# A change to a kernel

A Trainium2 kernel in Tile for eight cores. Each change is traced through the code before it is run; then its result is given, and at the end why.

## The inputs

From the reference program:

~~~python
kernel_name = 'mk_macaron_d1_jaxref_r8_bac1ad'
~~~

The reference program's inputs, by name, type and shape, before any split over the cores:

~~~text
L0_attn_x: bfloat16 [8, 256, 128]
L0_attn_norm_w: bfloat16 [128]
L0_attn_Wq: bfloat16 [128, 128]
L0_attn_bq: bfloat16 [128]
L0_attn_Wk: bfloat16 [128, 128]
L0_attn_bk: bfloat16 [128]
L0_attn_Wv: bfloat16 [128, 128]
L0_attn_bv: bfloat16 [128]
L0_attn_Wo: bfloat16 [128, 128]
L0_attn_bo: bfloat16 [128]
L0_ffn_w_gate: bfloat16 [128, 8]
L0_ffn_b_gate: bfloat16 [8]
L0_ffn_W1: bfloat16 [8, 128, 512]
L0_ffn_b1: bfloat16 [8, 512]
L0_ffn_W2: bfloat16 [8, 512, 128]
L0_ffn_b2: bfloat16 [8, 128]
~~~

## The kernel

This version passes the check below. Parts that the changes do not touch are left out, as marked.

~~~python
# ... lines 1 to 5 stand in the diff
BF16 = mybir.dt.bfloat16
ALU = mybir.AluOpType
ACT = mybir.ActivationFunctionType
# ... lines 9 to 34 stand in the diff
    LAT = {"PE": 0.2, "DVE": 0.15, "ACT": 0.16, "POOL": 0.1, "SP": 0.0}
# ... lines 36 to 46 stand in the diff
        for k in writes:
            if k in self.writer:
                o["deps"].add(self.writer[k])
            for r in self.readers.get(k, ()):
                o["deps"].add(r)
        o["deps"].discard(o["n"])
        for k in reads:
            self.readers.setdefault(k, []).append(o["n"])
        for k in writes:
            self.writer[k] = o["n"]
            self.readers[k] = []
        if bank:
            for k in writes[:slots]:
                self.alloc[k] = bank
# ... lines 61 to 136 stand in the diff
        for start, n, eng, dur in plan:
            if eng == "PE":
                while True:
                    rate = 0.00085 if t < cold else 0.00042
                    cols = min(224, int((start - margin - t - 0.016) / rate) // 16 * 16)
                    if cols < 64:
                        break
                    extra.append((t, None, cols, 0.0))
                    t += cols * rate + 0.016
                t = max(t, start + dur)
        return sorted(plan + extra, key=lambda r: (r[0], -1 if r[1] is None else r[1]))
def kernel(tc, ins, outs):
    nc = tc.nc
    out = outs[0]
    x_in = ins["L0_attn_x"]
    es = ExitStack()
    with es:
# ... lines 154 to 157 left out
        pools = {"A": psA, "B": psB, "C": psC}
        P = Plan({"A": 4, "B": 3})
        T = {}
        def S(name, shape, dt=FP32):
            if name in T:
                return T[name]
            T[name] = const.tile(list(shape), dt, name=name)
            return T[name]
        def psum(pool, name, shape, dt=FP32):
            T[name] = pools[pool].tile(list(shape), dt, name=name, tag=pool)
            return T[name]
        idle = psC.tile([128, 512], FP32, name="idle", tag="idle")
        ENG = {"DVE": nc.vector, "ACT": nc.scalar, "POOL": nc.gpsimd}
        def copy(eng, o, i):
            if eng == "ACT":
                nc.scalar.copy(o, i)
            else:
                ENG[eng].tensor_copy(o, i)
        def pe(dur, reads, writes, fn, bank=None, **kw):
            P.op((("PE", dur),), reads, writes, lambda e: fn(), bank, **kw)
        def dve(dur, reads, writes, fn, **kw):
            P.op((("DVE", dur),), reads, writes, lambda e: fn(), **kw)
        def act(dur, reads, writes, fn, **kw):
# ... lines 181 to 193 stand in the diff
        bgb = S("bgb", [128, E], BF16)
        b2r = S("b2r", [E, 128], BF16)
        wqkvo = S("wqkvo", [128, 4, 128], BF16)
        brow = S("brow", [5, 128], BF16)
        nwb = S("nwb", [128, 128], BF16)
        w1d, w2d = ins["L0_ffn_W1"], ins["L0_ffn_W2"]
        def row(nm):
# ... lines 201 to 258 stand in the diff
            nc.tensor.matmul(psg[:], onesb[:], wg[:], start=True, stop=True)
        pe(0.07, ("onesb", "wg"), ("psg",), sums, bank="B")
        dve(0.07, ("psg",), ("sneg",), lambda: nc.vector.tensor_scalar_mul(sneg[:], T["psg"][:], -1.0))
# ... lines 262 to 269 stand in the diff
            nc.gpsimd.affine_select(out=tri[:], in_=tri[:], compare_op=ALU.is_ge, fill=0.0, base=0,
                                    pattern=[[1, 128]], channel_multiplier=-1)
        pool(0.4, (), ("tri",), mk_tri)
        def cut(eng, p):
            if eng == "POOL":
                nc.gpsimd.affine_select(out=p[:], in_=p[:], compare_op=ALU.is_ge, fill=0.0, base=0,
                                        pattern=[[0, 4], [1, 128]], channel_multiplier=-1)
            else:
                nc.vector.tensor_tensor(p[:], p[:], tri[:].unsqueeze(1).to_broadcast([128, 4, 128]), ALU.mult)
# ... lines 279 to 300 stand in the diff
            def tr():
# ... lines 302 to 309 stand in the diff
                copies(0.158, 0.131, (kx,), ("xh" + nm,), lambda: xh[:], lambda: x)
                P.op((("POOL", 0.41), ("DVE", 0.202)), (kx, "xh" + nm), ("xl" + nm,), lambda g: ENG[g].tensor_tensor(
                    xl[:], x, xh[:], ALU.subtract))
                parts = [(xh[:], "xh" + nm), (xl[:], "xl" + nm)]
            n = len(parts)
            xg = S("xg" + nm, [128, n, 128], BF16)
            def trg():
                pq = psum("B", "pq" + nm, [128, n, 128], BF16)
                for k in range(n):
                    nc.tensor.transpose(pq[:, k, :], parts[k][0], ident[:])
            pe(0.07 * n, tuple(k for _, k in parts) + ("ident",), ("pq" + nm,), trg, bank="B")
            copies(0.158 + 0.09 * (n - 1), 0.131 + 0.07 * (n - 1), ("pq" + nm,), ("xg" + nm,), lambda: xg[:], lambda: T["pq" + nm][:])
            def gate():
                pg = psum("B", "pg" + nm, [128, E])
                for k in range(n):
                    nc.tensor.matmul(pg[:], xg[:, k, :], wg[:], start=(k == 0), stop=(k == n - 1))
            pe(0.06 * n, ("xg" + nm, "wg"), ("pg" + nm,), gate, bank="B")
            lc = S("lc" + nm, [128, E])
            lg, mx, ix = S("lg" + nm, [128, E]), S("mx" + nm, [128, 8]), S("ix" + nm, [128, 8], mybir.dt.uint32)
            nmx, se, ex = S("nmx" + nm, [128, 1]), S("se" + nm, [128, 1]), S("ex" + nm, [128, E])
            ixf, hp, w = S("ixf" + nm, [128, 1]), S("hp" + nm, [128, 1]), S("w" + nm, [128, E])
            wb, wT, bias = S("wb" + nm, [128, E], BF16), S("wT" + nm, [E, 128], BF16), S("bias" + nm, [128, 128])
            dve(0.077, ("pg" + nm, "sneg", "mv" + nm), ("lc" + nm,), lambda: nc.vector.scalar_tensor_tensor(
                lc[:], sneg[:], T["mv" + nm][:, 0:1], T["pg" + nm][:], ALU.mult, ALU.add))
            dve(0.077, ("lc" + nm, "r" + nm, "bgb"), ("lg" + nm,), lambda: nc.vector.scalar_tensor_tensor(
                lg[:], lc[:], T["r" + nm][:], bgb[:], ALU.mult, ALU.add))
            dve(0.077, ("lg" + nm,), ("mx" + nm,), lambda: nc.vector.max(mx[:], lg[:]))
            dve(0.07, ("mx" + nm,), ("nmx" + nm,), lambda: nc.vector.tensor_scalar(
                nmx[:], mx[:, 0:1], -1.0, math.log(2.0), ALU.mult, ALU.add))
            act(0.29, ("lg" + nm, "nmx" + nm), ("ex" + nm, "se" + nm), lambda: nc.scalar.activation(
                ex[:], lg[:], ACT.Exp, bias=nmx[:], accum_out=se[:]))
# ... lines 341 to 343 left out
            dve(0.195, ("ixf" + nm, "hp" + nm, "iota8"), ("w" + nm,), lambda: nc.vector.tensor_scalar(
                w[:], iota8[:], ixf[:], hp[:], ALU.is_equal, ALU.mult))
            pool(0.15, ("w" + nm,), ("wb" + nm,), lambda: nc.gpsimd.tensor_copy(wb[:], w[:]))
            def trw():
                pw = psum("B", "pw" + nm, [E, 128], BF16)
                nc.tensor.transpose(pw[:], wb[:], ident[:])
            pe(0.07, ("wb" + nm, "ident"), ("pw" + nm,), trw, bank="B")
            copies(0.158, 0.131, ("pw" + nm,), ("wT" + nm,), lambda: wT[:], lambda: T["pw" + nm][:])
            def mmb():
                pc = psum("B", "pc" + nm, [128, 128])
                nc.tensor.matmul(pc[:], wT[:], b2r[:], start=True, stop=True)
# ... lines 355 to 379 stand in the diff
                dve(0.263, ("py" + q, "w" + nm, ki), (ko,), lambda o=o, q=q, e=e, i=i: nc.vector.scalar_tensor_tensor(
                    o, T["py" + q][:], w[:, e:e + 1], i, ALU.mult, ALU.add))
# ... lines 382 to 406 stand in the diff
                nc.tensor.transpose(pw[:, j, :], wqkvo[:, j, :], ident[:])
        pe(0.3, ("ident",) + tuple("wqkvo%d" % j for j in range(4)), ("pwT",), trq, bank="A")
        def trb():
            pbr = psum("B", "pbr", [128, 6], BF16)
            nc.tensor.transpose(pbr[:, 0:5], brow[:], ident[0:5, 0:5])
        pe(0.1, ("ident",) + tuple("brow%d" % j for j in range(5)), ("pbr",), trb, bank="B")
        bcol, bcolb = S("bcol", [128, 6]), S("bcolb", [128, 6], BF16)
        dve(0.07, ("pbr",), ("bcol",), lambda: nc.vector.tensor_copy(bcol[:, 0:5], T["pbr"][:, 0:5]))
        dve(0.07, ("pbr",), ("bcolb",), lambda: nc.vector.tensor_copy(bcolb[:, 0:5], T["pbr"][:, 0:5]))
# ... lines 416 to 421 stand in the diff
        copies(0.158, 0.131, ("pwT",), ("WTo",), lambda: WT[:, 3, :], lambda: T["pwT"][:, 3, :])
        bob = S("bob", [128, 128])
        def mmbo():
            pbo = psum("B", "pbo", [128, 128])
            nc.tensor.matmul(pbo[:], bcolb[:, 2:3].to_broadcast([128, 128]), WT[:, 3, :], start=True, stop=False)
            nc.tensor.matmul(pbo[:], bcolb[:, 3:4].to_broadcast([128, 128]), ident[:], start=False, stop=True)
# ... lines 428 to 437 stand in the diff
            def trx(s=s):
                pt = psum("B", "ptm" + s, [128, 128], BF16)
                nc.tensor.transpose(pt[:], T["nm" + s][:], ident[:])
            pe(0.07, ("nm" + s, "ident"), ("ptm" + s,), trx, bank="B")
            xcT = S("xcT" + s, [128, 128], BF16)
            copies(0.158, 0.131, ("ptm" + s,), ("xcT" + s,), lambda xcT=xcT: xcT[:], lambda s=s: T["ptm" + s][:])
            def mmqk(s=s, xcT=xcT):
                pk = psum("B", "pk" + s, [128, 2, 128])
                nc.tensor.matmul(pk[:, 0, :], WT[:, 0, :], xcT[:], start=True, stop=True)
                nc.tensor.matmul(pk[:, 1, :], WT[:, 1, :], xcT[:], start=True, stop=True)
            pe(0.14, ("WT", "xcT" + s), ("pk" + s,), mmqk, bank="B")
            def mmv(s=s, xcT=xcT):
# ... lines 450 to 480 stand in the diff
                nc.vector.tensor_reduce(hm[:], ident[:].rearrange("p (h d) -> p h d", d=8), AX.X, ALU.add)
        dve(0.2, ("ident",), ("hm",), mk_hm)
        nrm, top, thr = S("nrm", [H, 2, 2]), S("top", [H, 2]), S("thr", [H, 1])
        one16, over, fl = S("one16", [H, 1]), S("over", [H, 1]), S("fl", [1, 1])
        pool(0.1, (), ("thr",), lambda: nc.gpsimd.memset(thr[:], LIMIT ** 2))
        pool(0.1, (), ("one16",), lambda: nc.gpsimd.memset(one16[:], 1.0))
# ... lines 487 to 499 stand in the diff
        dve(0.07, ("top", "thr"), ("over",), lambda: nc.vector.scalar_tensor_tensor(
            over[:], top[:, 0:1], top[:, 1:2], thr[:], ALU.mult, ALU.is_gt))
        def mmf():
            pf = psum("B", "pf", [1, 1])
            nc.tensor.matmul(pf[:], over[:], one16[:], start=True, stop=True)
        pe(0.2, ("over", "one16"), ("pf",), mmf, bank="B")
        dve(0.07, ("pf",), ("fl",), lambda: nc.vector.tensor_scalar(fl[:], T["pf"][:], 1.0, None, ALU.min))
        def values(t, i):
            if i == 0:
                psum("B", "po%d" % t, [128, H, 9])
            for j in range(4):
                h = 4 * i + j
                for kt in range(t + 1):
                    nc.tensor.matmul(T["po%d" % t][:, h, :], T["P%d%d%d" % (t, i, kt)][:, j, :], T["va%d" % kt][:, h, :],
                                     start=(kt == 0), stop=(kt == t))
        def post(t):
            s = str(t)
            rec, ob, oT = S("rec" + s, [128, H]), S("ob" + s, [128, H, 8], BF16), S("oT" + s, [128, 128], BF16)
            dve(0.165, ("po" + s,), ("rec" + s,), lambda s=s, rec=rec: nc.vector.reciprocal(rec[:], T["po" + s][:, :, 8]))
            dve(0.202, ("po" + s, "rec" + s), ("ob" + s,), lambda s=s, rec=rec, ob=ob: nc.vector.tensor_tensor(
                ob[:], T["po" + s][:, :, 0:8], rec[:].unsqueeze(2).to_broadcast([128, H, 8]), ALU.mult))
            def tro(s=s, ob=ob):
                pt = psum("B", "pto" + s, [128, 128], BF16)
                nc.tensor.transpose(pt[:], ob[:].rearrange("p h d -> p (h d)"), ident[:])
            pe(0.1, ("ob" + s, "ident"), ("pto" + s,), tro, bank="B")
            copies(0.158, 0.131, ("pto" + s,), ("oT" + s,), lambda oT=oT: oT[:], lambda s=s: T["pto" + s][:])
            def mmo(s=s, oT=oT):
                pp = psum("B", "pp" + s, [128, 128])
                nc.tensor.matmul(pp[:], oT[:], WT[:, 3, :], start=True, stop=True)
            pe(0.07, ("oT" + s, "WTo"), ("pp" + s,), mmo, bank="B")
# ... lines 530 to 536 stand in the diff
                    names = [("%d%d%d" % (t, i, kt), slice(32 * i, 32 * i + 32)) for i in (2 * pair, 2 * pair + 1)]
                    def score(t=t, kt=kt, names=names):
# ... lines 539 to 545 stand in the diff
                        if kt == t:
                            P.op((("POOL", 0.58), ("DVE", 0.335)), ("P" + q, "tri"), ("P" + q,), lambda g, q=q: cut(g, T["P" + q]))
            for i in range(4):
                pe(0.11 * (t + 1), tuple("P%d%d%d" % (t, i, kt) for kt in range(t + 1)) + tuple("va%d" % kt for kt in range(t + 1)),
# ... lines 550 to 558 stand in the diff
                if n is None:
                    nc.tensor.matmul(idle[:, 0:eng], zero[:, 0:128], zero[:, 0:eng], start=True, stop=True)
                else:
                    P.ops[n]["fn"](eng)
        fls, fm, fi = S("fls", [1, 8]), S("fm", [1, 1]), S("fi", [1, 1], mybir.dt.int32)
        with tc.collective(replica_groups=[list(range(8))], shared_outs=[fls[:]], sems=1) as cc:
            (recv,) = cc.sems
            cc.remote_dma_broadcast_einops(fls[:].unsqueeze(2), fl[:], remote_sem=recv, repeat="R p f -> S p R f")
# ... lines 567 to 570 left out
        def gather(t, nm):
            every = S("every" + nm, [128, 8, 128], BF16)
            with tc.collective(replica_groups=[list(range(8))], shared_outs=[every[:]], sems=1) as cc:
                (recv,) = cc.sems
                cc.remote_dma_broadcast_einops(every[:], mine[t][:], remote_sem=recv, repeat="R p f -> S p R f")
# ... lines 576 to 579 left out
        with tc.If(unsafe > 0, preferred_fallthrough_block=False):
            P = Plan({})
            for t in range(2):
                for i in range(4):
                    ss, m = [], []
                    rows = slice(32 * i, 32 * i + 32)
                    for kt in range(t + 1):
                        q = "%d%d%d" % (t, i, kt)
                        sc = psum("A", "r" + q, [128, 4, 128])
                        for j in range(4):
                            nc.tensor.matmul(sc[:, j, :], T["qz%d" % t][rows, j, :], T["kT%d" % kt][rows, :], start=True, stop=True)
                        sd = S("sd%d" % kt, [128, 4, 128])
                        nc.vector.tensor_copy(sd[:], sc[:])
                        if kt == t:
                            nc.gpsimd.affine_select(out=sd[:], in_=sd[:], compare_op=ALU.is_ge, fill=-1e30, base=0,
                                                    pattern=[[0, 4], [-1, 128]], channel_multiplier=1)
                        mk = S("rm" + q, [128, 4])
                        nc.vector.tensor_reduce(mk[:], sd[:], AX.X, ALU.max)
                        ss.append(sd)
                        m.append(mk)
                    if t == 1:
                        nc.vector.tensor_tensor(m[0][:], m[0][:], m[1][:], ALU.max)
                    for kt in range(t + 1):
                        q = "%d%d%d" % (t, i, kt)
                        sd, pq = ss[kt], S("pq%d" % kt, [128, 4, 128], BF16)
                        nc.vector.tensor_tensor(sd[:], sd[:], m[0][:].unsqueeze(2).to_broadcast([128, 4, 128]), ALU.subtract)
                        nc.scalar.activation(pq[:], sd[:], ACT.Exp)
                        pp = psum("A", "rp" + q, [128, 4, 128], BF16)
                        for j in range(4):
                            nc.tensor.transpose(pp[:, j, :], pq[:, j, :], ident[:])
                        nc.vector.tensor_copy(T["P" + q][:], pp[:])
# ... lines 611 to 617 stand in the diff
            gather(1, "1")
~~~

## The check

Each version is built for the chip and then run in the instruction-level simulator with its race detector on. The run must end, and the outputs must be finite and agree with the reference within bounds. A version can fail by a data race, a semaphore race, a deadlock, NaN or inf, wrong values, a read of memory that it has not written, or a refusal by the build. The simulator fills memory that was never written with NaN and refuses most reads of bytes that still belong to an earlier tile. Tile gives a tile its slot at its first write; tiles of one tag take their slots in the order in which the code first writes them, while other ready work may be reordered; a deadlock over slots is found when the kernel is built.

## Change 1, to the kernel above

~~~diff
--- before.py
+++ after.py
@@ -1,5 +1,4 @@
 import math
-import re
 from contextlib import ExitStack
 from concourse import mybir
 FP32 = mybir.dt.float32
@@ -9,26 +8,13 @@
 AX = mybir.AxisListType
 E = 8
 H = 16
-NB = 4
+NB = 0
 COLD = 13.6
 LIMIT = 60.0
 MARGIN = 0.03
-AHEAD = (3.0, 0.0, 4.0, 0.0)
 RMS = (1.0 + 1e-6) ** -0.5
-BOOST = {
-    "P0": -7.0, "P1": -65.9, "W1s2": -0.7, "acc.a1": -18.2, "ixb1": -4.9, "kT0": -4.8, "kT1": -0.9, "lca0": -18.9,
-    "lcb1": -29.4, "mva0": -11.0, "mvb1": -44.5, "mxa1": 26.4, "nwc": -6.3, "pca1": -17.0, "ph.a0": -3.5,
-    "ph.b0": -7.3, "ph.b1": -95.9, "pl1": -3.5, "pl2": -35.0, "po1": -20.6, "pqb1": -4.8, "psg": 14.9,
-    "py.a0": -16.2, "py.a1": -25.0, "py.b0": -31.2, "s1": -12.1, "va1": 1.5, "xa0": -8.3, "xa1": 7.4, "xcT0": 9.5,
-}
-def group(k):
-    m = re.match(r"^(ph|h|py|acc)\d([ab]\d)$", k)
-    if m:
-        return m.group(1) + "." + m.group(2)
-    m = re.match(r"^(s|P)(\d)\d\d$", k)
-    if m:
-        return m.group(1) + m.group(2)
-    return k
+ORDER = """
+"""
 def input_shard_spec():
     return {"L0_attn_x": (("core_a", "core_b", "hbm"), None, None)}
 class Plan:
@@ -36,11 +22,9 @@
     def __init__(self, banks):
         self.ops, self.writer, self.readers = [], {}, {}
         self.banks, self.alloc, self.users = banks, {}, {}
-        self.extra = 0.0
-    def op(self, where, reads, writes, fn, bank=None, at=0.0, boost=0.0, slots=1, spare=None):
-        o = dict(where=where, fn=fn, at=at, deps=set(), succ=[], bank=bank, keys=set(reads) | set(writes),
-                 boost=boost + self.extra + BOOST.get(group(writes[0]), 0.0), n=len(self.ops), wr=writes, slots=slots,
-                 spare=self.writer[spare] if spare else None)
+    def op(self, where, reads, writes, fn, bank=None, at=0.0, slots=1):
+        o = dict(where=where, fn=fn, at=at, deps=set(), bank=bank, keys=set(reads) | set(writes),
+                 n=len(self.ops), wr=writes, slots=slots)
         for k in reads:
             if k in self.writer:
                 o["deps"].add(self.writer[k])
@@ -61,76 +45,34 @@
         self.ops.append(o)
         for k in o["keys"]:
             self.users.setdefault(k, []).append(o["n"])
-    def order(self):
-        ops = self.ops
-        for o in ops:
+    def given(self):
+        seq, eng = [], {}
+        for w in ORDER.split() or [str(n) for n in range(len(self.ops))]:
+            n = int(w.rstrip("PDAGS"))
+            seq.append(n)
+            eng[n] = {"P": "PE", "D": "DVE", "A": "ACT", "G": "POOL", "S": "SP"}.get(w[-1], self.ops[n]["where"][0][0])
+        return seq, eng
+    def place(self, seq, eng):
+        ops, free, end, result = self.ops, {e: 0.0 for e in self.LAT}, {}, []
+        last = {b: [None] * n for b, n in self.banks.items()}
+        for n in seq:
+            o, e = ops[n], eng[n]
+            t = max(o["at"], free[e])
             for d in o["deps"]:
-                ops[d]["succ"].append(o["n"])
-        for o in reversed(ops):
-            t = min(w[1] for w in o["where"])
-            lat = self.LAT[o["where"][0][0]]
-            o["path"] = t + max([lat + ops[s]["path"] for s in o["succ"]], default=0.0)
-            o["prio"] = o["path"] + o["boost"]
-        free = {e: 0.0 for e in self.LAT}
-        slots = {b: [0.0] * n for b, n in self.banks.items()}
-        held, left = {}, {k: len(self.users[k]) for k in self.alloc}
-        done, result, wait = {}, [], set(range(len(ops)))
-        ready = [o["n"] for o in ops if not o["deps"]]
-        missing = {o["n"]: len(o["deps"]) for o in ops}
-        while ready:
-            best = None
-            cands = []
-            for n in ready:
-                o = ops[n]
-                t0 = o["at"]
-                if o["bank"]:
-                    if len(slots[o["bank"]]) < o["slots"] + (o["spare"] is not None and o["spare"] not in done):
-                        continue
-                    t0 = max(t0, sorted(slots[o["bank"]])[o["slots"] - 1])
-                for eng, dur in o["where"]:
-                    t = max(t0, free[eng])
-                    for d in o["deps"]:
-                        e2, end = done[d]
-                        t = max(t, end + (self.LAT[e2] if (e2 != eng or eng in ("DVE", "POOL", "ACT")) else 0.0))
-                    cands.append((t, eng, dur, n))
-            assert cands, "no slot"
-            first = {}
-            for t, eng, dur, n in cands:
-                first[eng] = min(first.get(eng, 1e9), t)
-            t_min = min(first.values())
-            pick = [c for c in cands if c[0] <= t_min + 0.03]
-            ends = {}
-            for t, eng, dur, n in cands:
-                if n not in ends or t + dur < ends[n][0]:
-                    ends[n] = (t + dur, eng)
-            good = [c for c in pick if ends[c[3]][1] == c[1]] or None
-            if good is None:
-                pool = [c for c in cands if ends[c[3]][1] == c[1]]
-                tm = min(c[0] for c in pool)
-                good = [c for c in pool if c[0] <= tm + 0.03]
-            t, eng, dur, n = max(good, key=lambda c: (ops[c[3]]["prio"], -c[3]))
-            o = ops[n]
-            if o["bank"]:
-                for k in o["wr"][:o["slots"]]:
-                    slots[o["bank"]].remove(min(slots[o["bank"]]))
-                    held[k] = 0.0
-            free[eng] = t + dur
-            done[n] = (eng, t + dur)
-            result.append((t, n, eng, dur))
-            ready.remove(n)
-            for k in o["keys"]:
-                if k in left:
-                    left[k] -= 1
-                    held[k] = max(held.get(k, 0.0), t + dur + self.LAT[eng])
-                    if left[k] == 0:
-                        slots[self.alloc[k]].append(held[k])
-            for s in o["succ"]:
-                missing[s] -= 1
-                if missing[s] == 0:
-                    ready.append(s)
-        assert len(result) == len(ops), "stuck"
-        self.makespan = max(r[0] + r[3] for r in result)
-        result.sort(key=lambda r: (r[0], r[1]))
+                t = max(t, end[d] + (self.LAT[eng[d]] if eng[d] != e or e in ("DVE", "POOL", "ACT") else 0.0))
+            for k in o["wr"][:o["slots"]] if o["bank"] else ():
+                slot = last[o["bank"]]
+                when = [0.0 if u is None else max((end[m] + (0.0 if eng[m] == "PE" else self.LAT[eng[m]])
+                                                   if m in end else math.inf) for m in self.users[u]) for u in slot]
+                t = max(t, min(when))
+                slot[when.index(min(when))] = k
+            end[n] = t + dict(o["where"])[e]
+            if e != "SP":
+                free[e] = end[n]
+            result.append((t, n, e, dict(o["where"])[e]))
+        assert len(result) == len(ops) and max(end.values()) < math.inf, "stuck"
+        self.makespan = max(end.values())
+        result.sort(key=lambda r: r[0])
         return result
     def with_fill(self, plan, first, cold, margin):
         extra, t = [], first
@@ -181,13 +123,13 @@
             P.op((("ACT", dur),), reads, writes, lambda e: fn(), **kw)
         def pool(dur, reads, writes, fn, **kw):
             P.op((("POOL", dur),), reads, writes, lambda e: fn(), **kw)
-        def at_boost(b):
-            P.extra = b
         def copies(ta, td, reads, writes, o, i, **kw):
             P.op((("DVE", td), ("ACT", ta)), reads, writes, lambda e: copy(e, o(), i()), **kw)
         x0 = S("x0", [128, 2, 128], BF16)
         W1 = S("W1", [128, E, 512], BF16)
-        wl = S("wl", [1, NB, 512], BF16)
+        wl = S("wl", [1, max(NB, 1), 512], BF16)
+        W1s = S("W1s", [128, E, 512], BF16)
+        B8 = S("B8", [E, 512], BF16)
         Wl = S("Wl", [128, max(E - NB, 1), 512], BF16)
         W2 = S("W2", [128, E, 4, 128], BF16)
         wg = S("wg", [128, E], BF16)
@@ -201,58 +143,77 @@
             return ins[nm][:].rearrange("(o e) -> o e", o=1)
         clock = [8.9]
         chan = [9.8]
-        def load(keys, o, i, size, eng="SP"):
+        def load(keys, o, i, size, after=()):
             issue = clock[0]
             clock[0] += 0.38
             chan[0] = max(chan[0], issue + 1.0) + size
-            P.op((("SP", 0.0),), (), tuple("_" + k for k in keys), lambda e: nc.sync.dma_start(out=o, in_=i), at=issue, boost=1000.0 - issue)
+            P.op((("SP", 0.0),), after, tuple("_" + k for k in keys), lambda e: nc.sync.dma_start(out=o, in_=i), at=issue)
             for k in keys:
-                P.op((("SP", 0.0),), ("_" + k,), (k,), lambda e: None, at=chan[0] + 1.0, boost=0.0)
+                P.op((("SP", 0.0),), ("_" + k,), (k,), lambda e: None, at=chan[0] + 1.0)
         def load1(a, b):
-            load(["W1_%d" % e for e in range(a, b)], W1[0:127, a:b, :], w1d[a:b, 0:127, :].rearrange("e d m -> d e m"), 0.395 * (b - a))
+            load(["W1_%d" % e for e in range(a, b)], W1[:, a:b, :], w1d[a:b].rearrange("e d m -> d e m"), 0.395 * (b - a))
         def load2(a, b):
             load(["W2_%d" % e for e in range(a, b)], W2[:, a:b], w2d[a:b].rearrange("e (p t) d -> p e t d", t=4), 0.397 * (b - a))
         load(["x0"], x0[:], x_in[0].rearrange("(t p) d -> p t d", p=128), 0.364)
-        load(["wl"], wl[:], w1d[0:NB, 127, :].unsqueeze(0), 0.02)
-        load1(0, 2)
+        load(["B8"], B8[:], ins["L0_ffn_b1"][:, :], 0.03)
+        load1(0, 1)
         load(["wg"], wg[:], ins["L0_ffn_w_gate"][:, :], 0.06)
-        load(["b1"], W1[127:128, :, :], ins["L0_ffn_b1"][:, :].unsqueeze(0), 0.03)
         load(["bgb"], bgb[:], row("L0_ffn_b_gate").to_broadcast([128, E]), 0.06)
+        load(["b2r"], b2r[:], ins["L0_ffn_b2"][:, :], 0.03)
+        load1(1, 2)
         load2(0, 2)
         load1(2, 4)
         load2(2, 4)
         load1(4, 6)
-        if NB < E:
-            load(["Wl"], Wl[0:127], w1d[NB:E, 127, :].unsqueeze(0).to_broadcast([127, E - NB, 512]), 0.394 * (E - NB))
         load2(4, 6)
         load1(6, 8)
         load2(6, 8)
+        load(["b1"], W1s[127:128, :, :], ins["L0_ffn_b1"][:, :].unsqueeze(0), 0.03)
+        if NB:
+            load(["wl"], wl[:], w1d[0:NB, 127, :].unsqueeze(0), 0.02)
+        def loadl(k):
+            load(["Wl%d" % (k // 4)], Wl[0:127, k - NB:k - NB + 4], w1d[k:k + 4, 127, :].unsqueeze(0).to_broadcast([127, 4, 512]), 0.394 * 4)
+        if NB < 4:
+            loadl(0)
         for j, nm in enumerate(("Wq", "Wk", "Wv", "Wo")):
             load(["wqkvo%d" % j], wqkvo[:, j, :], ins["L0_attn_" + nm][:, :], 0.19)
-        zero = S("zero", [128, 512], BF16)
-        dve(0.3, (), ("zero",), lambda: nc.vector.memset(zero[:], 0.0), boost=99)
+        for j, nm in enumerate(("attn_bq", "attn_bk", "attn_bv", "attn_bo", "attn_norm_w")):
+            load(["brow%d" % j], brow[j:j + 1, :], row("L0_" + nm), 0.02)
+        load(["nwb"], nwb[:], row("L0_attn_norm_w").to_broadcast([128, 128]), 0.1)
+        if NB < 8:
+            loadl(4)
+        zero = S("zero", [128, 224], BF16)
+        nc.vector.memset(zero[:], 0.0)
         mhalf = S("mhalf", [128, 1])
-        dve(0.06, (), ("mhalf",), lambda: nc.vector.memset(mhalf[:], -0.5), boost=98)
+        nc.vector.memset(mhalf[:], -0.5)
         warm = S("warm", [128, 1])
-        act(1.4, ("mhalf",), ("warm",), lambda: nc.scalar.activation(warm[:], mhalf[:], ACT.Exp), boost=99)
+        nc.scalar.activation(warm[:], mhalf[:], ACT.Exp)
         ones = S("ones", [1, 128], BF16)
-        dve(0.15, (), ("ones",), lambda: nc.vector.memset(ones[:], 1.0), boost=97)
-        for k in ("a0", "a1", "b0", "b1"):
+        dve(0.15, (), ("ones",), lambda: nc.vector.memset(ones[:], 1.0))
+        xA = S("xA", [128, 2, 128], BF16)
+        for k in ("b0", "b1"):
             S("xT" + k, [128, 128], BF16)
-            dve(0.15, (), ("xT" + k,), lambda k=k: nc.vector.memset(T["xT" + k][:], 1.0), boost=50)
+            dve(0.15, (), ("xT" + k,), lambda k=k: nc.vector.memset(T["xT" + k][:], 1.0))
         identf = S("identf", [128, 128])
         def mk_identf():
             nc.gpsimd.memset(identf[:], 0.0)
             nc.gpsimd.affine_select(out=identf[:], in_=identf[:], compare_op=ALU.not_equal, fill=1.0, base=0,
                                     pattern=[[-1, 128]], channel_multiplier=1)
-        pool(1.0, (), ("identf",), mk_identf, boost=99)
+        pool(1.0, (), ("identf",), mk_identf)
         iota8 = S("iota8", [128, E])
         pool(0.1, (), ("iota8",), lambda: nc.gpsimd.iota(iota8[:], pattern=[[1, E]], base=0, channel_multiplier=0,
-                                                         allow_small_or_imprecise_dtypes=True), boost=60)
+                                                         allow_small_or_imprecise_dtypes=True))
         ident = S("ident", [128, 128], BF16)
         dve(0.135, ("identf",), ("ident",), lambda: nc.vector.tensor_copy(ident[:], identf[:]))
+        b1c = S("b1c", [128, 4, E])
+        def trb1():
+            pb = psum("B", "pb1", [128, 4, E], BF16)
+            for mt in range(4):
+                nc.tensor.transpose(pb[:, mt, :], B8[:, mt::4], ident[0:E, 0:E])
+        pe(0.3, ("B8", "ident"), ("pb1",), trb1, bank="B")
+        dve(0.1, ("pb1",), ("b1c",), lambda: nc.vector.tensor_copy(b1c[:], T["pb1"][:]))
         onesb = S("onesb", [128, 128], BF16)
-        pool(0.2, (), ("onesb",), lambda: nc.gpsimd.memset(onesb[:], 1.0), boost=55)
+        pool(0.2, (), ("onesb",), lambda: nc.gpsimd.memset(onesb[:], 1.0))
         sneg = S("sneg", [128, E])
         def sums():
             psg = psum("B", "psg", [128, E])
@@ -262,8 +223,6 @@
         jm = S("jm", [128, 4])
         dve(0.2, ("ident",), ("jm",), lambda: nc.vector.tensor_reduce(
             jm[:], ident[:].rearrange("p (i j d) -> p j i d", i=4, j=4), AX.XY, ALU.add))
-        jmb = S("jmb", [128, 4, 128], BF16)
-        pool(0.55, ("jm",), ("jmb",), lambda: nc.gpsimd.tensor_copy(jmb[:], jm[:].unsqueeze(2).to_broadcast([128, 4, 128])))
         tri = S("tri", [128, 128], BF16)
         def mk_tri():
             nc.gpsimd.memset(tri[:], 1.0)
@@ -279,22 +238,32 @@
         for t in range(2):
             S("va%d" % t, [128, H, 9], BF16)
             pool(0.15, (), ("va%d" % t,), lambda t=t: nc.gpsimd.memset(T["va%d" % t][:], 1.0))
-        def gload(key, o, i, at):
-            pool(0.53, (), ("_" + key,), lambda: nc.gpsimd.dma_start(out=o, in_=i), at=at)
-            P.op((("SP", 0.0),), ("_" + key,), (key,), lambda e: None, at=chan[0] + 1.2)
-        gload("b2r", b2r[:], ins["L0_ffn_b2"][:, :], 13.0)
-        for j, nm in enumerate(("attn_bq", "attn_bk", "attn_bv", "attn_bo", "attn_norm_w")):
-            gload("brow%d" % j, brow[j:j + 1, :], row("L0_" + nm), 13.2)
-        gload("nwb", nwb[:], row("L0_attn_norm_w").to_broadcast([128, 128]), 13.4)
         def norm(x, kx, eps, nm, odt, ready=()):
             st, mv, v, r = S("st" + nm, [128, 6]), S("mv" + nm, [128, 2]), S("ve" + nm, [128, 1]), S("r" + nm, [128, 1])
             n = S("n" + nm, [128, 128], odt)
             dve(0.2, (kx,), ("st" + nm,), lambda: nc.vector.bn_stats(out=st[:], in_=x))
             dve(0.075, ("st" + nm,), ("mv" + nm,), lambda: nc.vector.bn_aggr(out=mv[:], in_=st[:]))
             dve(0.07, ("mv" + nm,), ("ve" + nm,), lambda: nc.vector.tensor_scalar(v[:], mv[:, 1:2], eps, None, ALU.add))
-            pool(0.505, ("ve" + nm, "mhalf"), ("r" + nm,), lambda: nc.gpsimd.tensor_tensor(r[:], v[:], mhalf[:], ALU.pow))
+            pool(0.505, ("ve" + nm,), ("r" + nm,), lambda: nc.gpsimd.tensor_tensor(r[:], v[:], mhalf[:], ALU.pow))
             dve(0.256, (kx, "mv" + nm, "r" + nm), ("n" + nm,), lambda: nc.vector.tensor_scalar(
                 n[:], x, mv[:, 0:1], r[:], ALU.subtract, ALU.mult))
+        def hidden(e):
+            h = S("h%da" % e, [128, 4, 256], BF16)
+            for half in range(2):
+                q = "%d%s" % (e, "xy"[half])
+                def up(q=q, half=half):
+                    ph = psum("A", "ph" + q, [128, 2, 256])
+                    for k in range(2):
+                        nc.tensor.matmul(ph[:, k, :], W1[:, e, 2 * half + k::4], xA[:], start=True, stop=True)
+                pe(0.264, ("W1_%d" % e, "xTa0", "xTa1"), ("ph" + q,), up, bank="A")
+                for k in range(2):
+                    mt = 2 * half + k
+                    def relu(g, q=q, k=k, mt=mt):
+                        if g == "ACT":
+                            nc.scalar.activation(h[:, mt, :], T["ph" + q][:, k, :], ACT.Relu, bias=b1c[:, mt, e:e + 1])
+                        else:
+                            nc.vector.tensor_scalar(h[:, mt, :], T["ph" + q][:, k, :], b1c[:, mt, e:e + 1], 0.0, ALU.add, ALU.max)
+                    P.op((("ACT", 0.295), ("DVE", 0.331)), ("ph" + q, "b1c"), ("h%da%d" % (e, mt),), relu)
         def ffn(x, kx, dst, kd, f, t):
             nm = "%s%d" % (f, t)
             norm(x, kx, 1e-5, nm, BF16)
@@ -302,8 +271,11 @@
                 pt = psum("B", "pt" + nm, [128, 128], BF16)
                 nc.tensor.transpose(pt[:], T["n" + nm][:], ident[:])
             pe(0.07, ("n" + nm, "ident"), ("pt" + nm,), tr, bank="B")
-            xT = T["xT" + nm]
-            copies(0.158, 0.131, ("pt" + nm,), ("xT" + nm,), lambda: xT[0:127, :], lambda: T["pt" + nm][0:127, :])
+            xT = T["xT" + nm] if f == "b" else None
+            if f == "a":
+                copies(0.158, 0.131, ("pt" + nm,), ("xT" + nm,), lambda: xA[:, t, :], lambda: T["pt" + nm][:])
+            else:
+                copies(0.158, 0.131, ("pt" + nm,), ("xT" + nm,), lambda: xT[0:127, :], lambda: T["pt" + nm][0:127, :])
             parts = [(x, kx)]
             if f == "b":
                 xh, xl = S("xh" + nm, [128, 128], BF16), S("xl" + nm, [128, 128], BF16)
@@ -355,25 +327,24 @@
             pe(0.07, ("wT" + nm, "b2r"), ("pc" + nm,), mmb, bank="B")
             copies(0.158, 0.198, ("pc" + nm,), ("bias" + nm,), lambda: bias[:], lambda: T["pc" + nm][:])
             acc = [S("acc%d" % k + nm, [128, 128]) for k in range(2)]
+            yield
             for e in range(E):
                 q = "%d%s" % (e, nm)
-                h = S("h" + q, [128, 4, 128], BF16)
-                def up(e=e, q=q):
-                    ph = psum("A", "ph" + q, [128, 4, 128])
-                    for mt in range(4):
-                        nc.tensor.matmul(ph[:, mt, :], W1[:, e, mt::4], xT[:], start=True, stop=True)
-                def relu(eng, h=h, q=q):
-                    if eng == "ACT":
-                        nc.scalar.activation(h[:], T["ph" + q][:], ACT.Relu)
-                    else:
-                        nc.vector.tensor_scalar(h[:], T["ph" + q][:], 0.0, None, ALU.max)
-                pe(0.27, ("W1s%d" % e, "b1", "xT" + nm), ("ph" + q,), up, bank="A")
-                P.op((("ACT", 0.478),), ("ph" + q,), ("h" + q,), relu)
+                if f == "a":
+                    h, kh = T["h%da" % e][:, :, 128 * t:128 * t + 128], tuple("h%da%d" % (e, mt) for mt in range(4))
+                else:
+                    h, kh = S("h" + q, [128, 4, 128], BF16), ("h" + q,)
+                    def up(e=e, q=q):
+                        ph = psum("A", "ph" + q, [128, 4, 128])
+                        for mt in range(4):
+                            nc.tensor.matmul(ph[:, mt, :], W1s[:, e, mt::4], xT[:], start=True, stop=True)
+                    pe(0.27, ("W1s%d" % e, "b1", "xT" + nm), ("ph" + q,), up, bank="A")
+                    act(0.478, ("ph" + q,), kh, lambda h=h, q=q: nc.scalar.activation(h[:], T["ph" + q][:], ACT.Relu))
                 def down(e=e, q=q, h=h):
                     py = psum("B", "py" + q, [128, 128])
                     for mt in range(4):
                         nc.tensor.matmul(py[:], h[:, mt, :], W2[:, e, mt, :], start=(mt == 0), stop=(mt == 3))
-                pe(0.27, ("h" + q, "W2_%d" % e), ("py" + q,), down, bank="B", spare="w" + nm)
+                pe(0.27, kh + ("W2_%d" % e,), ("py" + q,), down, bank="B")
                 ka = "acc%d" % (e % 2) + nm
                 i, ki = (x, kx) if e == 0 else (bias[:], "bias" + nm) if e == 1 else (acc[e % 2][:], ka)
                 o, ko = (dst, kd) if e == E - 1 else (acc[e % 2][:], ka)
@@ -382,25 +353,29 @@
                 if e == E - 2:
                     dve(0.202, ("acc0" + nm, "acc1" + nm), ("acc1" + nm,), lambda: nc.vector.tensor_tensor(
                         acc[1][:], acc[0][:], acc[1][:], ALU.add))
+                yield
         for e in range(E):
             k = "W1_%d" % e
             if e < NB:
                 def spread(e=e):
                     pl = psum("A", "pl%d" % e, [128, 512])
                     nc.tensor.matmul(pl[:], ones[:], wl[:, e, :], start=True, stop=True)
-                pe(0.43 if e == 0 else 0.22, ("ones", "wl"), ("pl%d" % e,), spread, bank="A", at=0.0 if e == 0 else COLD)
+                pe(0.43, ("ones", "wl"), ("pl%d" % e,), spread, bank="A")
                 dve(0.602, (k, "pl%d" % e), ("W1s%d" % e,), lambda e=e: nc.vector.tensor_tensor(
-                    W1[0:127, e, :], W1[0:127, e, :], T["pl%d" % e][0:127, :], ALU.subtract), at=12.9 if e == 0 else 0.0)
+                    W1s[0:127, e, :], W1[0:127, e, :], T["pl%d" % e][0:127, :], ALU.subtract))
             else:
-                P.op((("DVE", 0.335), ("POOL", 1.45)), (k, "Wl"), ("W1s%d" % e,), lambda g, e=e: ENG[g].tensor_tensor(
-                    W1[0:127, e, :], W1[0:127, e, :], Wl[0:127, e - NB, :], ALU.subtract))
+                P.op((("DVE", 0.335), ("POOL", 1.45)), (k, "Wl%d" % (e // 4)), ("W1s%d" % e,), lambda g, e=e: ENG[g].tensor_tensor(
+                    W1s[0:127, e, :], W1[0:127, e, :], Wl[0:127, e - NB, :], ALU.subtract))
         x1 = [S("x1%d" % t, [128, 128]) for t in range(2)]
         x2 = [S("x2%d" % t, [128, 128]) for t in range(2)]
         mine = [S("mine%d" % t, [128, 128], BF16) for t in range(2)]
-        for t in range(2):
-            at_boost(AHEAD[0] if t == 0 else 0.0)
-            ffn(x0[:, t, :], "x0", x1[t][:], "x1%d" % t, "a", t)
-        at_boost(0.0)
+        rest = [ffn(x0[:, t, :], "x0", x1[t][:], "x1%d" % t, "a", t) for t in range(2)]
+        for r in rest:
+            next(r)
+        for e in range(E):
+            hidden(e)
+            for r in rest:
+                next(r)
         def trq():
             pw = psum("A", "pwT", [128, 4, 128], BF16)
             for j in range(4):
@@ -416,6 +391,9 @@
         nwc, nwr, WT = S("nwc", [128, 1]), S("nwr", [128, 128]), S("WT", [128, 4, 128], BF16)
         dve(0.07, ("bcol",), ("nwc",), lambda: nc.vector.tensor_scalar_mul(nwc[:], bcol[:, 4:5], RMS))
         pool(0.49, ("nwb",), ("nwr",), lambda: nc.gpsimd.tensor_scalar(nwr[:], nwb[:], RMS, None, ALU.mult))
+        bqj, jm8 = S("bqj", [128, 4]), S("jm8", [128, 4])
+        dve(0.07, ("jm",), ("jm8",), lambda: nc.vector.tensor_scalar_mul(jm8[:], jm[:], 8.0 ** -0.5))
+        dve(0.07, ("bcol", "jm8"), ("bqj",), lambda: nc.vector.tensor_scalar_mul(bqj[:], jm8[:], bcol[:, 0:1]))
         bq8 = S("bq8", [128, 1])
         dve(0.07, ("bcol",), ("bq8",), lambda: nc.vector.tensor_scalar_mul(bq8[:], bcol[:, 0:1], 8.0 ** -0.5))
         dve(0.325, ("pwT", "nwc"), ("WT",), lambda: nc.vector.tensor_scalar(WT[:, 0:3, :], T["pwT"][:, 0:3, :], nwc[:], None, ALU.mult))
@@ -428,10 +406,8 @@
         pe(0.14, ("bcolb", "WTo", "ident"), ("pbo",), mmbo, bank="B")
         copies(0.158, 0.198, ("pbo",), ("bob",), lambda: bob[:], lambda: T["pbo"][:])
         for t in range(2):
-            at_boost(AHEAD[1] if t == 0 else 0.0)
             s = str(t)
-            qk = S("qk" + s, [128, 2, 128], BF16)
-            T["qT" + s], T["kT" + s] = qk[:, 0, :], qk[:, 1, :]
+            S("kT" + s, [128, 128], BF16)
             S("qz" + s, [128, 4, 128], BF16)
             S("res" + s, [128, 128])
             norm(x1[t][:], "x1" + s, 1e-11 / (1.0 + 1e-6), "m" + s, BF16)
@@ -450,31 +426,30 @@
                 pv = psum("B", "pv" + s, [128, 128])
                 nc.tensor.matmul(pv[:], xcT[:], WT[:, 2, :], start=True, stop=True)
             pe(0.07, ("WT", "xcT" + s), ("pv" + s,), mmv, bank="B")
-            def mkq(e, s=s):
-                if e == "ACT":
-                    nc.scalar.activation(T["qT" + s], T["pk" + s][:, 0, :], ACT.Identity, bias=bq8[:], scale=8.0 ** -0.5)
-                else:
-                    nc.vector.tensor_scalar(T["qT" + s], T["pk" + s][:, 0, :], bcol[:, 0:1], 8.0 ** -0.5, ALU.add, ALU.mult)
             def mkk(e, s=s):
                 if e == "ACT":
-                    nc.scalar.activation(T["kT" + s], T["pk" + s][:, 1, :], ACT.Identity, bias=bcol[:, 1:2])
+                    nc.scalar.activation(T["kT" + s][:], T["pk" + s][:, 1, :], ACT.Identity, bias=bcol[:, 1:2])
                 else:
-                    nc.vector.tensor_scalar(T["kT" + s], T["pk" + s][:, 1, :], bcol[:, 1:2], None, ALU.add)
-            P.op((("DVE", 0.258), ("ACT", 0.251)), ("pk" + s, "bcol", "bq8"), ("qT" + s,), mkq)
-            P.op((("ACT", 0.251), ("DVE", 0.258)), ("pk" + s, "bcol"), ("kT" + s,), mkk)
-            dve(0.335, ("qT" + s, "jmb"), ("qz" + s,), lambda s=s: nc.vector.tensor_tensor(
-                T["qz" + s][:], T["qT" + s].unsqueeze(1).to_broadcast([128, 4, 128]), jmb[:], ALU.mult))
+                    nc.vector.tensor_scalar(T["kT" + s][:], T["pk" + s][:, 1, :], bcol[:, 1:2], None, ALU.add)
+            def mkq(e, j, s=s):
+                if e == "ACT":
+                    nc.scalar.activation(T["qz" + s][:, j, :], T["pk" + s][:, 0, :], ACT.Identity, bias=bqj[:, j:j + 1], scale=jm8[:, j:j + 1])
+                else:
+                    nc.vector.tensor_scalar(T["qz" + s][:, j, :], T["pk" + s][:, 0, :], jm8[:, j:j + 1], bqj[:, j:j + 1], ALU.mult, ALU.add)
+            for j in range(4):
+                P.op((("DVE", 0.198), ("ACT", 0.2)), ("pk" + s, "jm8", "bqj"), ("qz%s%d" % (s, j),), lambda e, j=j, mkq=mkq: mkq(e, j))
+            P.op((("ACT", 0.2), ("DVE", 0.198)), ("pk" + s, "bcol"), ("kT" + s,), mkk)
             copies(0.158, 0.198, ("pv" + s,), ("va" + s,), lambda s=s: T["va" + s][:, :, 0:8],
                    lambda s=s: T["pv" + s][:].rearrange("p (h d) -> p h d", d=8))
             xa, xb = S("xa" + s, [128, 128]), S("xb" + s, [128, 128])
             P.op((("POOL", 0.763), ("DVE", 0.202)), ("x1" + s, "mvm" + s, "rm" + s), ("xa" + s,), lambda g, s=s, t=t, xa=xa: ENG[g].tensor_scalar(
-                xa[:], x1[t][:], T["mvm" + s][:, 0:1], T["rm" + s][:], ALU.subtract, ALU.mult), boost=-3)
+                xa[:], x1[t][:], T["mvm" + s][:, 0:1], T["rm" + s][:], ALU.subtract, ALU.mult))
             P.op((("POOL", 0.41), ("DVE", 0.202)), ("xa" + s, "nwr"), ("xa" + s,), lambda g, xa=xa: ENG[g].tensor_tensor(
-                xa[:], xa[:], nwr[:], ALU.mult), boost=-3)
+                xa[:], xa[:], nwr[:], ALU.mult))
             P.op((("POOL", 0.41), ("DVE", 0.202)), ("x1" + s, "bob"), ("xb" + s,), lambda g, t=t, xb=xb: ENG[g].tensor_tensor(
-                xb[:], x1[t][:], bob[:], ALU.add), boost=-3)
+                xb[:], x1[t][:], bob[:], ALU.add))
             P.op((("POOL", 0.41), ("DVE", 0.202)), ("xa" + s, "xb" + s), ("res" + s,), lambda g, s=s, xa=xa, xb=xb: ENG[g].tensor_tensor(
-                T["res" + s][:], xa[:], xb[:], ALU.add), boost=-3)
+                T["res" + s][:], xa[:], xb[:], ALU.add))
         hm = S("hm", [128, H], BF16)
         def mk_hm():
             with nc.allow_low_precision(reason="zeros and ones"):
@@ -487,13 +462,14 @@
         for t in range(2):
             s = str(t)
             sq = S("sq" + s, [128, 2, 128], BF16)
-            P.op((("POOL", 0.75), ("ACT", 0.295)), ("qT" + s, "kT" + s), ("sq" + s,), lambda g, s=s, sq=sq: (
-                nc.scalar.activation(sq[:], T["qk" + s][:], ACT.Square) if g == "ACT" else
-                nc.gpsimd.tensor_tensor(sq[:], T["qk" + s][:], T["qk" + s][:], ALU.mult)))
+            act(0.2, ("pk" + s, "bq8"), ("sqq" + s,), lambda s=s, sq=sq: nc.scalar.activation(
+                sq[:, 0, :], T["pk" + s][:, 0, :], ACT.Square, bias=bq8[:], scale=8.0 ** -0.5))
+            act(0.2, ("pk" + s, "bcol"), ("sqk" + s,), lambda s=s, sq=sq: nc.scalar.activation(
+                sq[:, 1, :], T["pk" + s][:, 1, :], ACT.Square, bias=bcol[:, 1:2]))
             def mmn(s=s, sq=sq):
                 pn = psum("B", "pn" + s, [H, 2, 128])
                 nc.tensor.matmul(pn[:], hm[:], sq[:], start=True, stop=True)
-            pe(0.13, ("hm", "sq" + s), ("pn" + s,), mmn, bank="B")
+            pe(0.13, ("hm", "sqq" + s, "sqk" + s), ("pn" + s,), mmn, bank="B")
             dve(0.335, ("pn" + s,), ("nrm" + s,), lambda s=s, t=t: nc.vector.tensor_reduce(
                 nrm[:, t, :], T["pn" + s][:], AX.X, ALU.max))
         dve(0.07, ("nrm0", "nrm1"), ("top",), lambda: nc.vector.tensor_tensor(top[:], nrm[:, 0, :], nrm[:, 1, :], ALU.max))
@@ -530,7 +506,6 @@
             dve(0.202, ("pp" + s, "res" + s), ("x2" + s,), lambda s=s, t=t: nc.vector.tensor_tensor(
                 x2[t][:], T["pp" + s][:], T["res" + s][:], ALU.add))
         for t in range(2):
-            at_boost(AHEAD[2] if t == 0 else 0.0)
             s = str(t)
             for kt in range(t + 1):
                 for pair in range(2):
@@ -539,7 +514,7 @@
                         for q, rows in names:
                             ps = psum("A", "s" + q, [128, 4, 128])
                             nc.tensor.matmul(ps[:], T["kT%d" % kt][rows, :], T["qz%d" % t][rows], start=True, stop=True)
-                    pe(0.43, ("kT%d" % kt, "qz" + s), tuple("s" + q for q, _ in names), score, bank="A", slots=2)
+                    pe(0.43, ("kT%d" % kt,) + tuple("qz%s%d" % (s, j) for j in range(4)), tuple("s" + q for q, _ in names), score, bank="A", slots=2)
                     for q, _ in names:
                         S("P" + q, [128, 4, 128], BF16)
                         act(0.478, ("s" + q,), ("P" + q,), lambda q=q: nc.scalar.activation(T["P" + q][:], T["s" + q][:], ACT.Exp))
@@ -550,9 +525,8 @@
                    ("po" + s,), lambda t=t, i=i: values(t, i), bank="B" if i == 0 else None)
             post(t)
         for t in range(2):
-            at_boost(AHEAD[3] if t == 0 else 0.0)
-            ffn(x2[t][:], "x2%d" % t, mine[t][:], "mine%d" % t, "b", t)
-        plan = P.with_fill(P.order(), 9.3, COLD, MARGIN)
+            list(ffn(x2[t][:], "x2%d" % t, mine[t][:], "mine%d" % t, "b", t))
+        plan = P.with_fill(P.place(*P.given()), 9.3, COLD, MARGIN)
         print("planned", P.makespan)
         with tc.manual_schedule():
             for _, n, eng, dur in plan:
@@ -611,7 +585,7 @@
                     values(t, i)
                 post(t)
             for t in range(2):
-                ffn(x2[t][:], "x2%d" % t, mine[t][:], "mine%d" % t, "b", t)
+                list(ffn(x2[t][:], "x2%d" % t, mine[t][:], "mine%d" % t, "b", t))
             for o in P.ops:
                 o["fn"](o["where"][0][0])
             gather(0, "0")
~~~

### Trace

1. The hunks in order.
   - Header: `re`, `AHEAD`, `BOOST`, `group` go; `NB = 0`; `ORDER` is blank.
   - `Plan`: `order` becomes `given` + `place`; `boost`, `spare`, `extra` leave `op`.
   - Tiles: `wl` is sized `max(NB, 1)`; `W1s`, `B8`, `xA`, `b1c` are new; `zero` is 224 columns.
   - Loads: all go through `nc.sync`; W1 covers 128 rows; b1 goes to `W1s[127:128]` and `B8`; `Wl0`, `Wl1`.
   - Three setup instructions leave the plan; `xTa*` and `jmb` go.
   - `trb1` (tag B), `hidden` (tag A, [128,2,256]), `ffn` as a generator.
   - `bqj`, `jm8`; `qz` written from `pk` directly; `qT` gone; squares read `pk`.
   - Score keys; both `ffn` "b" calls are wrapped in `list`.

2. Scheduler: does an empty `ORDER` work? `"".split()` is an empty list, so the words are "0", "1", and so on. `w[-1]` is a digit, so `.get` returns `where[0][0]`. Program order means every dependency has an entry in `end`. The start satisfies t >= `end[d]`. Only SP ops have zero duration, and ties then sort by n in `with_fill`. Producers are therefore emitted before consumers. Since `free[e]` grows on PE, PE keeps the order of its tile allocations.

3. Can `place` reach infinity? A slot counts as free only when all users of its last tile are in `end`. The users now include the late squares of `pk`, so tag B (3 slots) is counted through attention. For t=0, `ptm0` is finished by its copy, `pk0` takes a slot and stays, and `pv0` is finished by `va0`. For t=1, `ptm1` takes one of two remaining slots and finishes; `pk1` takes one and stays; `pv1` takes the third. Both `pk` tiles plus `pv1` make three. Then `sqq0` and `sqk0` complete the users of `pk0` before `pn0`, and the same happens for t=1 before `pn1`. No infinity arises.

4. Other tag B spans: `pb1`, `psg`, `pt`, `pq`, `pg`, `pw`, `pc`, each `py`, `pbr` and `pbo` are consumed by ops coded immediately after, with at most two alive at once. `po0` lives through four `values` ops and `post`, where `pto0` and `pp0` use the others. Tag A: `hidden` takes two of 4 and its four relus follow; `pwT` ends at `WTo`; a score with `slots=2` takes two, and the second pick sees infinity for the first because its own score is not yet in `end`. The assertion holds, and each new tile is emitted only after the old slot's users. No slot deadlock follows from this order.

5. Generator order: `next(r)` once on each runs the gating part to the first `yield`. For e=0, `hidden(0)` records `h0a0`..`h0a3`, then each generator records its `down` and accumulate. For e=7 the last accumulate to `x1` is recorded before its `yield`. All eight are done, so the unfinished generator omits nothing. `list(...)` exhausts the "b" calls, in the fallback too.

6. Is the hidden layer for "a" still the same function? Formerly row 127 held the bias and W1 had its last row subtracted. Now `xA[:, t, :]` takes all 128 rows, W1 is unmodified and loaded in full, and the bias enters through `b1c`. `trb1` puts `B8[e, 4p+mt]` at `b1c[p, mt, e]`; `W1[:, e, 2 * half + k::4]` produces hidden unit 4p+mt on partition p with mt = 2*half+k. The bias indices match, and W2's `(p t)` split agrees.

7. `ph` is 2*256*4 = 2048 bytes, one bank. Two matmuls with `start=True` each clear the bank's bits, but neither accumulates later, and the PSUM rules say clearing affects bits and not data. The destination is [128,256] while `xA[:]` is [128,2,128]; element counts agree at 256 columns. Whether the builder requires equal rank is not stated by the Trainium skill; no printed line refuses it, so some doubt remains.

8. `pb1` is [128,4,8] bf16. Each transpose writes 8 two-byte elements at offset 16*mt: even run, 4-byte aligned, so the pairing rule for narrow transposes places each correctly. `b1c` is written by DVE before the relus, which read key `b1c`.

9. `W1s` for "b": with `NB = 0` only the else branch runs. `Wl[0:127, 0:4]` and `[0:127, 4:8]` are both loaded, and keys `Wl0`, `Wl1` match `e // 4`. The subtraction fills rows 0 to 126; DMA fills row 127, and `up` lists `W1s%d` and `b1`. `xTb*` is set to 1.0 first, so row 127 is one. `wl` is never written, but never read either, since `spread` does not run. W1s therefore has no NaN bytes.

10. Query path: qz = pk*jm8 + jm8*bq equals (pk+bq)*8^-0.5*jm, as formerly. Four ops write `qz%s%d`, and score lists all four. The squares use `bq8` with the same scale, and `bcol[:, 1:2]` for K. The fallback reads `T["qz%d"][rows, j, :]` and `T["kT%d"][rows, :]`, both real tiles now; `qT` and `qk` have no remaining printed reader.

11. Is `pk` read by ACT and DVE in one bank at once? The PSUM page makes that a collision, yet Tile serialises two engines on one bank of one tensor, and emission order is total, so this orders them without a cycle. The relus of one `ph` are both ACT under the default choice.

12. Setup outside the plan: `zero`, `mhalf`, `warm` are issued before `manual_schedule`, and Tile tracks their readers. Idle matmuls use at most 224 columns, equal to `zero`'s width. `mhalf` may leave the key list for that reason. No printed `boost=`, `spare=` or `at_boost` remains.

13. Space: `W1s` adds 8 KiB per partition and `Wl` 4 KiB; the "a" hidden tiles remain 16 KiB in total (8 of 2 KiB instead of 16 of 1 KiB). The growth is small.

14. Weighing: the schedule will be slower, since `W1s` subtractions precede the first normalisation on DVE, but order alone breaks nothing. The riskiest new access is the long-lived `pk` in a three-slot tag, closed by `sqk` being coded before each `pn`. The rank difference in `up` is the chief residual risk. A pass is expected.

Verdict before the run: it passes the check (chance of passing: 77 in 100).

### Result

The version passed the check.

## Why change 1 passed

A near version read memory that it had not written, or went out of bounds:

~~~text
concourse.bass_interp.WorkerFailure: Worker process crashed during simulation: 1 (exit code 1), 2 (exit code 1), 3 (exit code 1), 7 (exit code 1), 8 (exit code 1)
Worker 1 raised RuntimeError: Attempt to read data for sbuf tensor zero_120 (id: 18) accessed memory that's uninitialized
(The other workers' errors are in this exception's `raised`, and on stderr.)
~~~

From that version to this one:

~~~diff
--- before.py
+++ after.py
@@ -15,20 +15,4 @@
 RMS = (1.0 + 1e-6) ** -0.5
 ORDER = """
-0 12 1 67 57 66 69 118 8 62 20 111 2 94 95A 14 4 112 87 6 17 13 113 49 75 88 89 119A 7 72 114 73 90 120 96 51 74 97
-3 121 9 16 115 15 29 122 5 23 91 37 38 123 98 70 116 43 117A 92 21 25 35 124 99 32 93D 100 102 126 71 53 50 77 18
-10 55 19 125 103 128 33 59 101 138 139A 140D 135 137D 136A 270 24 56 68 148 149A 58 60 150A 104 145 146D 147D 155
-105 141 158 143 168 165 127 268 39 31 106 78 107 11 269 156A 157A 159A 129 142 130 30 26 160A 175 54 166A 144 167D
-108A 185 45 131 132D 176A 28 177A 186A 187D 170A 163 161 178 179A 47 151 198 169A 41 44 65 164 180D 199A 162 40 109
-110D 200A 195 197D 188 189A 190A 34 152 196D 48 27 46 181 76 52 183 184 210 212A 42 22 207 209A 182 171 172 201 191
-133 211A 202 217 208A 227A 192 213 222 203 223 153 214 134A 154 230 218 219 173 220 231 224 221 80G 63 232 233 174
-204 205 193 194 215 234 235 206 236A 226 237 216 240A 241A 225 249 239D 243A 250 228 242D 251 83G 238 283 229A 288
-86D 252 271 272 79D 253 273 244A 245G 85D 254 255D 257 286 287G 246D 256 284 289 274 285G 260D 293 259D 262D 36
-258A 261A 247G 264D 291 275 276 290D 292D 248D 265G 294 314 295 315 263D 296 309 297 317 316G 277 298 312 278 318G
-310 299 303 300D 304 305 266G 301 313D 306 307 302 279 311G 319 329 336D 330 331 337D 338 308 320 280 81D 332 339A
-321 322 333 267G 334 82G 340 61 323 335A 341 324 342 343 355 356 325 281 326D 344 282 363 345 346 327 364 328 371
-348 379 359 388 395A 347 357 389 367 84G 349 350 390 380 365 396D 358 391 397 384 366 351 392 352D 360 375 398A 399
-400 393 394D 401 402 361 372 403 376 368 404 405 373 374 353 426 385 354D 406 407 362 414 418 369 419 381 377 422
-408 409 415 370 382 386 434 378 383 410 427 416 430 411A 412 387 417 413D 423 438 420 421 428 424 429 443 435 425
-431 432 64 433 439 436 440 444 437 441 442 445 446
 """
 def input_shard_spec():
@@ -199,10 +183,10 @@
         if NB < 8:
             loadl(4)
-        zero = S("zero", [128, 512], BF16)
-        dve(0.3, (), ("zero",), lambda: nc.vector.memset(zero[:], 0.0))
+        zero = S("zero", [128, 224], BF16)
+        nc.vector.memset(zero[:], 0.0)
         mhalf = S("mhalf", [128, 1])
-        dve(0.06, (), ("mhalf",), lambda: nc.vector.memset(mhalf[:], -0.5))
+        nc.vector.memset(mhalf[:], -0.5)
         warm = S("warm", [128, 1])
-        act(1.4, ("mhalf",), ("warm",), lambda: nc.scalar.activation(warm[:], mhalf[:], ACT.Exp))
+        nc.scalar.activation(warm[:], mhalf[:], ACT.Exp)
         ones = S("ones", [1, 128], BF16)
         dve(0.15, (), ("ones",), lambda: nc.vector.memset(ones[:], 1.0))
@@ -261,5 +245,5 @@
             dve(0.075, ("st" + nm,), ("mv" + nm,), lambda: nc.vector.bn_aggr(out=mv[:], in_=st[:]))
             dve(0.07, ("mv" + nm,), ("ve" + nm,), lambda: nc.vector.tensor_scalar(v[:], mv[:, 1:2], eps, None, ALU.add))
-            pool(0.505, ("ve" + nm, "mhalf"), ("r" + nm,), lambda: nc.gpsimd.tensor_tensor(r[:], v[:], mhalf[:], ALU.pow))
+            pool(0.505, ("ve" + nm,), ("r" + nm,), lambda: nc.gpsimd.tensor_tensor(r[:], v[:], mhalf[:], ALU.pow))
             dve(0.256, (kx, "mv" + nm, "r" + nm), ("n" + nm,), lambda: nc.vector.tensor_scalar(
                 n[:], x, mv[:, 0:1], r[:], ALU.subtract, ALU.mult))
~~~

The riskiest place is the first matmul on the tensor engine. `with_fill` starts filler at 9.3 and emits `nc.tensor.matmul(idle[:, 0:eng], zero[:, 0:128], zero[:, 0:eng], start=True, stop=True)`; these fillers carry `None` instead of an op number, so no key in the plan ties them to the writer of `zero`.

What keeps it right is the bare `nc.vector.memset(zero[:], 0.0)`, traced while the plan is still being built and so ahead of every instruction emitted from the sorted plan. Tile then sees the write before the reads and orders them.

The near version recorded that memset as `dve(0.3, (), ("zero",), ...)`, with a filled `ORDER`. Its place then depended on the planned start, and nothing forced that start below the first filler's. Its message names `zero_120` as read while uninitialized, which is a filler emitted before the memset. Counted from the first load, that memset is op 61, and `ORDER` lists 61 far down, well after 87, the `bn_stats` of `x0`. Both run on DVE, and `x0` is planned to land at about 11.26, so the memset was planned after the first filler at 9.3.

`mhalf` is protected the same way: its memset is direct, so dropping its key from `pool(0.505, ("ve" + nm,), ...)` leaves the read behind the write. `zero` is 224 columns wide, matching `min(224, ...)`.

On a chip. No chip run of this version is shown, and a pass in the simulator leaves that open.

The trace in hindsight. The forecast was right. Step 12 decided it: "`zero`, `mhalf`, `warm` are issued before `manual_schedule`", with the 224-column width checked; it did not say that the fillers carry no dependency in the plan, so the main danger was only half named.

Step 13's growth of 4 KiB for `Wl` stands: [128, 8, 512] in BF16 is 8 KiB, against 4 KiB before. Step 14's remark that the `W1s` subtractions precede the first normalisation on DVE also holds: `rest` runs `norm` after the loop that records them, and the blank `ORDER` keeps program order on DVE.

The pass settles step 7's rank doubt.

To carry over. When filler instructions are emitted outside a planner's dependency keys, check that whatever they read is written by an instruction traced before the first filler, not by one that the plan may place after it.
